# A change to a kernel

A Trainium2 kernel in raw Bass. Each change is traced through the code before it is run; then its result is given, and at the end why.

## The inputs

From the reference program:

~~~python
kernel_name = 'mk_adj_resnorm_d4_adj_r2_7730d7'
~~~

The reference program's inputs, by name, type and shape:

~~~text
x: float32 [8, 1024, 128]
adj: int32 [1024, 1024]
L0_gnn_Wq: float32 [128, 128]
L0_gnn_bq: float32 [128]
L0_gnn_Wk: float32 [128, 128]
L0_gnn_bk: float32 [128]
L0_gnn_Wv: float32 [128, 128]
L0_gnn_bv: float32 [128]
L0_gnn_Wo: float32 [128, 128]
L0_gnn_bo: float32 [128]
L0_gnn_gamma: float32 [128]
L0_gnn_beta: float32 [128]
L1_gnn_wq: float32 [128, 128]
L1_gnn_bq: float32 [128]
L1_gnn_wk: float32 [128, 128]
L1_gnn_bk: float32 [128]
L1_gnn_wv: float32 [128, 128]
L1_gnn_bv: float32 [128]
L1_gnn_wo: float32 [128, 128]
L1_gnn_bo: float32 [128]
L2_gnn_W: float32 [128, 128]
L2_gnn_a: float32 [256, 1]
L3_gnn_W: float32 [4, 128, 32]
L3_gnn_a: float32 [4, 64]
~~~

## The kernel

This version passes the check below. Parts that the changes do not touch are left out, as marked.

~~~python
from contextlib import ExitStack
import concourse.bass as bass
from concourse import mybir
F32 = mybir.dt.float32
F32R = mybir.dt.float32r
BF16 = mybir.dt.bfloat16
F16 = mybir.dt.float16
I32 = mybir.dt.int32
ALU = mybir.AluOpType
ACT = mybir.ActivationFunctionType
AX = mybir.AxisListType
P = 128
GRAPHS, NODES, F = 8, 1024, 128
BLOCKS = NODES // P
HALF = 512
IB = HALF // P
TILES = BLOCKS * 2
LAYERS = 4
HEADS = (4, 4, 1, 4)
WIDTH = tuple(F // h for h in HEADS)
UNITS = tuple(GRAPHS * h for h in HEADS)
UNIT0 = tuple(sum(UNITS[:n]) for n in range(LAYERS))
SHIFT0 = tuple(sum(UNITS[1:n]) for n in range(LAYERS))
BIG = 2.0 ** 100
LEAST = -(2.0 ** 66)
# ... lines 26 to 28 left out
SLOPE = 0.2
# ... lines 30 to 32 left out
UNROLL = 4
RING = 4
CREDIT = 32
SHIFT_CREDIT = 1
DEEP = 8
LAGS = (6, 6, 6, 6)
# ... lines 39 to 55 stand in the diff
    with ExitStack() as ctx:
        def sb(name, shape, dt=F32):
            return ctx.enter_context(nc.sbuf_tensor(name, shape, dt))
        def sem(name):
            return ctx.enter_context(nc.semaphore(name))
        ps = ctx.enter_context(nc.psum_tensor("ps", [P, 8, HALF], F32))
        pf = ps[:, :, :].rearrange("p b n -> p (b n)")
        x_d = nc.dram_tensor("x_d", (GRAPHS, P, BLOCKS, F), F32, kind="Internal").ap()
# ... lines 64 to 69 left out
        row_d = nc.dram_tensor("row_d", (4, GRAPHS * 8, NODES), F32, kind="Internal").ap()
# ... lines 71 to 73 left out
        ident_b = sb("ident_b", [P, P], BF16)
# ... lines 75 to 82 left out
        mask_n = sb("mask_n", [P, BLOCKS, NODES], BF16)
        mask_t = sb("mask_t", [P, BLOCKS, NODES], BF16)
        empty = sb("empty", [P, NODES], BF16)
        diag = sb("diag", [P, 2, BLOCKS, P], BF16)
        sel = sb("sel", [P, 3, P], F32R)
# ... lines 88 to 99 left out
        full = sb("full", [P, 2, NODES])
        part = sb("part", [P, 2, 2, 2, NODES], F32R)
        rowp = part[0:8, :, :, :, :].rearrange("p g a b n -> p g (a b) n")
# ... lines 103 to 107 left out
        qs = sb("qs", [P, UNROLL, NODES], F32R)
        ks = sb("ks", [P, UNROLL, NODES], F32R)
        vs = sb("vs", [P, UNROLL, BLOCKS * V3W], BF16)
        adj_i = vs[:, :, :].rearrange("p u n -> p (u n)").bitcast(I32)[:, 0:4 * NODES].rearrange(
# ... lines 112 to 124 stand in the diff
        nshift = sb("nshift", [P, 2, BLOCKS])
        shrow = sb("shrow", [BLOCKS, 2, P], F32R)
        rden = sb("rden", [P, 8])
        blk = work[:, :, :].rearrange("p t f -> p (t f)").rearrange("p (t d j) -> p j t d", d=32, j=BLOCKS)
# ... lines 129 to 137 left out
        s_diag = sem("s_diag")
# ... lines 139 to 145 left out
        s_rst = [sem("s_rst0"), sem("s_rst1")]
        s_chain_a = sem("s_chain_a")
        s_chain_b = sem("s_chain_b")
        s_carry = sem("s_carry")
        s_hchain = sem("s_hchain")
# ... lines 151 to 158 stand in the diff
        s_flip = sem("s_flip")
        s_lo = sem("s_lo")
        s_lo_dve = sem("s_lo_dve")
        s_av = sem("s_av")
        s_accfree = sem("s_accfree")
        s_chfree = sem("s_chfree")
        s_nsc = sem("s_nsc")
        s_nmax = sem("s_nmax")
        s_shcol = sem("s_shcol")
        s_shT = sem("s_shT")
        s_shift = sem("s_shift")
# ... lines 170 to 206 left out
        s_ev = {name: sem("s_" + name) for name in EVENTS}
        def ev(name, stage, b):
            assert stage in EVENTS[name]
            return 2 + GRAPHS * EVENTS[name].index(stage) + b
        def before(name, stage, b):
            if stage in EVENTS[name]:
                return 1 + GRAPHS * EVENTS[name].index(stage) + b
            return 1 + GRAPHS * sum(s < stage for s in EVENTS[name])
# ... lines 215 to 220 left out
        def rst_before(stage, h):
            return 16 + 16 * 4 * (GRAPHS // 2) * stage + h * (16 * 4)
        def stk_at(layer, n, u):
            return 16 * sum(LOADS[m] * UNITS[m] // UNROLL for m in range(layer)) + (u + 1) * (16 * LOADS[layer])
        def rowm_at(layer, n, u):
            return 16 * sum(ROWMS[m] * UNITS[m] // UNROLL for m in range(layer)) + (u + 1) * (16 * ROWMS[layer])
        def low_done(layer, u, s):
# ... lines 228 to 234 left out
            return (s_lo_dve if mine else s_lo), CREDIT + before_layer + u * per_body + done
        def wait_low(eng, layer, u, s):
            signal, value = low_done(layer, u, s)
            eng.wait_ge(signal, value)
        def take_low(eng, layer, u, s):
            T, r = CREDIT + TILES * UNIT0[layer] + u * (TILES * UNROLL) + s, s % DEEP
            eng.wait_ge(s_exp, T + 1)
# ... lines 242 to 247 stand in the diff
            return CREDIT + TILES * SHIFT0[2] + BLOCKS * (U - SHIFT0[2])
        def loop(eng, layer, body):
            n = UNITS[layer] // UNROLL
            body(0, True, False)
# ... lines 252 to 276 left out
        def _(sp):
# ... lines 278 to 288 left out
            def load_graph(stage, b, q, h):
                src = one(x_in if stage < 2 else x_d, b).rearrange("a p t f -> (a p) t f")
# ... lines 291 to 365 left out
            def store_last(stage, b, q):
                if stage:
                    sp.wait_ge(s_ev["xn"], ev("xn", stage, b))
# ... lines 369 to 371 left out
            def load_unit(layer, u, m):
                g, n = u * UNROLL + m, m % UNROLL
                count = 0
                def go(dst, src):
                    nonlocal count
                    count += 1
                    sp.dma_start(dst, src).then_inc(s_stk[n], 16)
                if layer < 2:
                    for r, (a, c) in enumerate(((0, 0), (0, 1), (1, 0), (1, 1))[:4 - layer]):
                        go(qs[32 * r:32 * r + 32, n, :].bitcast(F32), q_d[a, bass.ds(g * 32, 32)])
                        go(ks[32 * r:32 * r + 32, n, :].bitcast(F32), k_d[c, bass.ds(g * 32, 32)])
                    go(vs[:, n, 0:BLOCKS * V3], one(v_d, g).rearrange("a p n -> (a p) n"))
# ... lines 384 to 392 stand in the diff
                    if layer == 2:
                        go(vs[:, n, :], one(v2_d, g).rearrange("a p n -> (a p) n"))
                    else:
                        go(vs[:, n, 0:BLOCKS * V3], one(v_d, g).rearrange("a p n -> (a p) n"))
                        go(zs[:, n, :], one(sum_d, g).rearrange("a p n -> (a p) n"))
                assert count == LOADS[layer]
            def place_shift(layer, g, n):
                sp.wait_ge(s_shift, SHIFT_CREDIT + SHIFT0[layer] + g + 1)
                sp.dma_start(qs[96:97, n, :].bitcast(F32).rearrange("a (t p) -> a t p", p=P),
                             shrow[:, n % 2, :].bitcast(F32)).then_inc(s_rowm[n], 16)
            def store_output(layer, g, n):
                sp.wait_ge(s_out, UNIT0[layer] + g + 1)
# ... lines 405 to 410 left out
            def heads(layer):
# ... lines 412 to 444 left out
        def _(pool):
# ... lines 446 to 513 left out
            def heads(layer):
# ... lines 515 to 520 left out
                pool.wait_ge(s_av, CREDIT + TILES * (UNIT0[layer] + UNITS[layer]))
            node(0)
            heads(0)
            pool.memset(ks[96:97, :, :].bitcast(F32), 1.0).then_inc(s_krow, 1)
# ... lines 525 to 527 left out
            pool.memset(qs[:, :, :].bitcast(F32), 0.0).then_inc(s_zero, 1)
            node(2)
            heads(2)
            for k in range(2 * BLOCKS):
                d = (mask_n if k % 2 else mask_t)[:, k // 2, k // 2 * P:(k // 2 + 1) * P]
                pool.tensor_copy(d, diag[:, k % 2, k // 2, :]).then_inc(s_diag, 1)
            node(3)
            heads(3)
            node(4)
        @block.scalar
        def _(act):
# ... lines 539 to 545 stand in the diff
                    if stage in (1, 2):
                        act.wait_ge(s_ev["cT_ps"], ev("cT_ps", stage, b))
                        act.wait_ge(s_ev["y_ps"], before("y_ps", stage, b))
                        act.activation(cT[:, :], pf[:, 0:NODES], ACT.Copy).then_inc(s_ev["cT"], 1)
                    if stage in (3, 4):
                        act.wait_ge(s_ev["eneg"], ev("eneg", stage, b))
                        act.activation(neg[:, :, :], neg[:, :, :], ACT.Exp).then_inc(s_ev["eexp"], 1)
                def project(b, q, h):
                    if stage == 4:
                        return
                    act.wait_ge(s_ev["xT_ps"], ev("xT_ps", stage, b))
                    act.wait_ge(s_ev["v_ps"], before("v_ps", stage, b))
                    act.activation(xT[:, :], pf[:, 4 * HALF:6 * HALF], ACT.Copy).then_inc(s_ev["xT"], 1)
                    if stage < 2:
                        act.wait_ge(s_rst[q], rst_before(stage, h))
                        for w, name in enumerate("qk"):
                            act.wait_ge(s_ev[name + "_ps"], ev(name + "_ps", stage, b))
                            act.activation(part[:, q, w, 0, :], pf[:, (6 - 2 * w) * HALF:(8 - 2 * w) * HALF],
                                           ACT.Identity, bias=bcol[:, 2 * stage + w:2 * stage + w + 1]
                                           ).then_inc(s_ev[name], 1)
                        split_v(b)
                        return
                    n = 2 * HEADS[stage]
                    act.wait_ge(s_ev["w_ps"], ev("w_ps", stage, b))
# ... lines 570 to 577 stand in the diff
                    act.wait_ge(s_ev["vf"], ev("vf", stage, b))
                    act.wait_ge(s_pst, pst_before(stage, b))
                    act.activation(piece(0), f, ACT.Copy).then_inc(s_ev["v0"], 1)
# ... lines 581 to 618 stand in the diff
            heads(0)
            node(1)
            heads(1)
            node(2)
            heads(2)
            node(3)
            heads(3)
            node(4)
        @block.tensor
        def _(pe):
            for name in ("cT_ps", "y_ps", "xT_ps", "q_ps", "k_ps", "w_ps", "v_ps", "row_ps"):
                pe.sem_inc(s_ev[name], 1)
            pe.sem_inc(s_av, CREDIT)
# ... lines 632 to 635 left out
            def node(stage):
                def finish(b, q, h):
# ... lines 638 to 641 left out
                    if stage == 2:
                        pe.wait_ge(s_ev["col"], before("col", stage, b) - 1)
                    for it in range(BLOCKS):
                        mm = pe.transpose(pf[:, it * P:(it + 1) * P], cs[:, q, it, :], ident[:, :])
                    mm.then_inc(s_ev["cT_ps"], 1)
                    pe.wait_ge(s_ev["cT"], ev("cT", stage, b))
                    pe.wait_ge(s_ev["y"], before("y", stage, b))
                    pe.wait_ge(s_ev["vf"], before("vf", stage, b) - 1)
                    for it in range(BLOCKS):
                        mm = pe.matmul(pf[:, 2 * HALF + it * P:2 * HALF + (it + 1) * P],
                                       cT[:, it * P:(it + 1) * P], wo, start=True, stop=True)
                    mm.then_inc(s_ev["y_ps"], 1)
                def project(b, q, h):
# ... lines 655 to 661 stand in the diff
                        pe.wait_ge(s_ev["xn"], ev("xn", stage, b))
                    for it in range(BLOCKS):
                        mm = pe.transpose(pf[:, 4 * HALF + it * P:4 * HALF + (it + 1) * P], xn[:, q, it, :],
                                          ident[:, :])
                    mm.then_inc(s_ev["xT_ps"], 1)
                    pe.wait_ge(s_ev["xT"], ev("xT", stage, b))
                    if stage < 2:
                        for w, name in enumerate("qk"):
                            if w == 0:
                                pe.wait_ge(s_ev["q2"], before("q2", stage, b))
                            for c in range(2):
                                mm = pe.matmul(ps[:, 6 - 2 * w + c, :], wts[:, 4 * stage + w, :],
                                               xT[:, c * HALF:(c + 1) * HALF], start=True, stop=True)
                            mm.then_inc(s_ev[name + "_ps"], 1)
# ... lines 676 to 680 left out
                    for c in range(2):
                        mm = pe.matmul(ps[:, 6 + c, :], wv, xT[:, c * HALF:(c + 1) * HALF],
# ... lines 683 to 690 left out
                    for it in range(BLOCKS):
                        mm = pe.matmul(ps[:, 0, it * n:(it + 1) * n], full[:, 0, it * P:(it + 1) * P], a,
                                       start=True, stop=True)
                    mm.then_inc(s_ev["row_ps"], 1)
                def project_v(b, wv):
                    pe.wait_ge(s_ev["vf"], before("vf", stage, b))
                    if stage in (1, 2):
                        latest = isinstance(b, int) and b == GRAPHS - 1
                        pe.wait_ge(s_ev["y"], ev("y", stage, b) + (0 if latest else 1))
                    for it in range(BLOCKS):
                        mm = pe.matmul(pf[:, 2 * HALF + it * P:2 * HALF + (it + 1) * P],
                                       xT[:, it * P:(it + 1) * P], wv, start=True, stop=True)
                    mm.then_inc(s_ev["v_ps"], 1)
                graphs(pe, finish, project)
            def heads(layer):
# ... lines 706 to 715 stand in the diff
                    pe.wait_ge(s_nmax, CREDIT + TILES * U + k - 1)
                    if k == 3:
                        pe.wait_ge(s_shift, SHIFT_CREDIT + U)
                    cut = slice(c * HALF, (c + 1) * HALF)
                    pe.matmul(bank, qs[0:96, n, it * P:(it + 1) * P], ks[0:96, n, cut],
                              start=True, stop=True).then_inc(s_nsc, 1)
                def turn_shift(n, U, taken=0):
# ... lines 723 to 730 stand in the diff
                        return CREDIT + TILES * UNIT0[layer] + u * (TILES * UNROLL) + s
                    def scores(s):
                        n, tt = s // TILES, s % TILES
                        c, j = tt // BLOCKS, tt % BLOCKS
                        cut, blk_j = slice(c * HALF, (c + 1) * HALF), slice(j * P, (j + 1) * P)
                        T = tile_value(s)
                        if tt == 0:
# ... lines 738 to 740 left out
                        if layer < 2:
                            bank = ps[:, s % RING, :]
                            if layer == 0:
                                if not (first and s < RING):
                                    pe.wait_ge(s_p, T - CREDIT - RING + 1)
                                mm = pe.matmul(bank, ks[:, n, blk_j], qs[:, n, cut], start=True, stop=True)
                            else:
                                pe.wait_ge(s_exp, T - RING + 1)
                                pe.matmul(bank, ident_b[:, :], mask_t[:, j, cut], start=True, stop=False)
# ... lines 750 to 766 stand in the diff
                        H = CREDIT + 2 * UNIT0[layer] + u * (2 * UNROLL) + s // BLOCKS
                        T = tile_value(s)
                        if layer == 0:
                            if j % 2 == 0:
                                pe.wait_ge(s_chfree, CREDIT + u * (TILES // 2 * UNROLL) + s // 2 - 1)
                        elif j == 0:
                            pe.wait_ge(s_accfree, H - (0 if layer == 2 else 1) - 2 * UNITS[0])
                        wait_low(pe, layer, u, s)
                        for it in range(IB):
                            if layer == 1:
# ... lines 777 to 779 left out
                                mm = pe.matmul(ps[:, 6 + c, at_a:at_a + 66], plo[:, r, it * P:(it + 1) * P],
                                               vs[:, n, at_v:at_v + 66], start=False, stop=True,
                                               skip_group_check=True)
# ... lines 783 to 792 left out
                            for h, half in enumerate((phi, plo)):
                                for v in range(3 - h):
                                    at = (j * 3 + v) * width
                                    mm = pe.matmul(acc, half[:, r, it * P:(it + 1) * P], vs[:, n, at:at + width],
                                                   start=opens and h == 0 and v == 0, stop=h == 1 and v == 1,
                                                   skip_group_check=True)
                            if layer == 3 and j == BLOCKS - 1:
                                at_i = c * HALF + it * P
                                for v in range(3):
                                    mm = pe.matmul(acc, empty[:, at_i:at_i + P], zs[:, n, v * 33:(v + 1) * 33],
                                                   start=False, stop=v == 2, skip_group_check=True)
                        mm.then_inc(s_av, 1)
                    total, lag = TILES * UNROLL, LAGS[layer]
                    for s in range(total + (lag if last else 0)):
                        n = s // TILES
                        tt = s % TILES
                        U = SHIFT0[layer] + u * UNROLL + n
# ... lines 810 to 828 stand in the diff
                                top_scores((n + 1) % UNROLL, tt + TILES - MAX_AT, U + 1)
# ... lines 830 to 856 stand in the diff
            node(1)
            pe.wait_ge(s_krow, 1)
            pe.wait_ge(s_flip, 1)
            heads(1)
            node(2)
            pe.wait_ge(s_mask, 4 * BLOCKS)
            pe.wait_ge(s_diag, 4 * BLOCKS)
            heads(2)
            node(3)
            pe.wait_ge(s_diag, 6 * BLOCKS)
            pe.wait_ge(s_ev["row"], ev("row", 3, GRAPHS - 1))
            for c in range(2):
                for j in range(BLOCKS):
                    mm = pe.matmul(ps[:, 4 + c, :], ones_b[:, :], mask_t[:, j, c * HALF:(c + 1) * HALF],
                                   start=j == 0, stop=j == BLOCKS - 1)
            mm.then_inc(s_cnt, 1)
            pe.wait_ge(s_empty, 1)
            heads(3)
        @block.vector
        def _(dve):
            for name in ("y", "eneg", "var", "var0", "xn", "col", "q2", "k2", "row2", "vf", "vsum", "vs"):
                dve.sem_inc(s_ev[name], 1)
            dve.sem_inc(s_shift, SHIFT_CREDIT)
            for s in (s_lo_dve, s_nmax, s_accfree, s_chfree):
                dve.sem_inc(s, CREDIT)
# ... lines 882 to 902 left out
            def node(stage):
                state = {}
                def link(ins):
                    state["n"] += 1
                    ins.then_inc(state["signal"], 1)
                    dve.wait_ge(state["signal"], state["base"] + state["n"])
# ... lines 909 to 912 left out
                def row(k):
# ... lines 914 to 969 left out
                def project(b, q, h):
# ... lines 971 to 983 left out
                    dve.wait_ge(s_rst[q], rst_before(stage, h))
                    if stage < 2:
                        for w, name in enumerate("qk"):
                            dve.wait_ge(s_ev[name], ev(name, stage, b))
                            dve.scalar_tensor_tensor(
                                part[:, q, w, 1, :], pf[:, (6 - 2 * w) * HALF:(8 - 2 * w) * HALF],
                                bcol[:, 2 * stage + w:2 * stage + w + 1], part[:, q, w, 0, :].bitcast(F32),
                                ALU.add, ALU.subtract).then_inc(s_ev[name + "2"], 1)
# ... lines 992 to 994 left out
                    if stage == 2:
                        make_masks(b, q, h)
                    n = 2 * HEADS[stage]
                    dve.wait_ge(s_pst, pst_before(stage, b))
# ... lines 999 to 1011 stand in the diff
                        link(dve.tensor_tensor(zf, zf, z(0), ALU.subtract))
                        link(dve.tensor_copy(z(1), zf))
                        dve.tensor_tensor(z(2), zf, z(1), ALU.subtract).then_inc(s_ev["vs"], 1)
                    end(CHAIN_B)
                graphs(dve, finish, project)
            def heads(layer):
                width = WIDTH[layer]
                per = HCHAIN[layer]
                chain0 = sum(HCHAIN[m] * UNITS[m] // UNROLL for m in range(layer))
                state = {}
                def link(ins):
                    state["n"] += 1
# ... lines 1024 to 1052 stand in the diff
                            dve.wait_ge(s_nmax, max_count(U + 1))
                        return
                    dve.wait_ge(s_nmax, CREDIT + TILES * U + k)
                    it, c = k // 2, k % 2
                    dve.wait_ge(s_nsc, TILES * U + k + 1)
                    dve.sem_inc(s_carry, 1)
                    dve.tensor_tensor_reduce(junk[:, 0:HALF], ps[:, 4 + c, :], mask_n[:, it, c * HALF:(c + 1) * HALF],
                                             1.0, LOWEST, ALU.add, ALU.max,
                                             accum_out=top[:, it, c:c + 1]).then_inc(s_nmax, 1)
                    if k == TILES - 1:
                        dve.wait_ge(s_nmax, CREDIT + TILES * U + TILES)
                def body(u, first, last):
# ... lines 1065 to 1068 left out
                    def tile_value(s):
                        return CREDIT + TILES * UNIT0[layer] + u * (TILES * UNROLL) + s
                    def settle(s):
                        T, r = tile_value(s), s % RING
                        if layer == 0:
                            c, j = s // BLOCKS % 2, s % BLOCKS
                            dve.wait_ge(s_score, T - CREDIT + 1)
                            dve.wait_ge(s_exp, T - RING + 1)
                            dve.scalar_tensor_tensor(arg[:, r, :], ps[:, r, :], -0.5,
                                                     mask_t[:, j, c * HALF:(c + 1) * HALF], ALU.max, ALU.min
# ... lines 1079 to 1091 stand in the diff
                    def blocks_done(s):
                        n, tt = s // TILES, s % TILES
                        c, j = tt // BLOCKS, tt % BLOCKS
                        acc = ps[:, 6 + s // 2 % 2, 0:2 * IB * 33].rearrange("p (a d) -> p a d", d=33)
                        dve.wait_ge(s_av, tile_value(s) + 1)
                        dve.wait_ge(s_chfree, CREDIT + u * (TILES // 2 * UNROLL) + s // 2)
                        link(dve.reciprocal(rden[:, 0:2 * IB], acc[:, :, 32]))
                        dve.tensor_tensor(blk[:, j - 1:j + 1, :, :],
                                          acc[:, :, 0:32].rearrange("p (j t) d -> p j t d", j=2),
                                          rden[:, 0:2 * IB].rearrange("p (j t) -> p j t", j=2).unsqueeze(3
                                          ).to_broadcast([P, 2, IB, 32]), ALU.mult).then_inc(s_chfree, 1)
                        if j == BLOCKS - 1:
                            dve.wait_ge(s_chfree, CREDIT + u * (TILES // 2 * UNROLL) + s // 2 + 1)
# ... lines 1105 to 1115 left out
                    def half_done(s):
                        n, tt = s // TILES, s % TILES
# ... lines 1118 to 1123 left out
                        for m, (bank, blocks) in enumerate(banks):
# ... lines 1125 to 1133 left out
                            link(dve.tensor_tensor(
                                outp[:, n % 2, at:at + blocks * width].rearrange("p (t d) -> p t d", d=width),
                                acc[:, :, 0:width],
                                rden[:, 0:blocks].unsqueeze(2).to_broadcast([P, blocks, width]), ALU.mult))
                        dve.sem_inc(s_accfree, 1)
                        if c == 1:
# ... lines 1140 to 1146 stand in the diff
                            take_low(dve, layer, u, low)
                        n = s // TILES
# ... lines 1149 to 1166 stand in the diff
                                blocks_done(e)
                            if layer and e % BLOCKS == BLOCKS - 1:
                                half_done(e)
                    want = per - (HPRE[layer] if last else 0) + HLEFT[layer] * (last - first)
# ... lines 1171 to 1183 stand in the diff
            heads(0)
            dve.wait_ge(s_p, TILES * UNITS[0])
            dve.tensor_scalar(mask_t[:, :, :], mask_t[:, :, :], 0.5, BIG, ALU.subtract, ALU.mult
                              ).then_inc(s_flip, 1)
            node(1)
            heads(1)
# ... lines 1190 to 1229 left out
~~~

## The check

Each version is built for the chip and then run in the instruction-level simulator with its race detector on. The run must end, and the outputs must be finite and agree with the reference within bounds. A version can fail by a data race, a semaphore race, a deadlock, NaN or inf, wrong values, a read of memory that it has not written, or a refusal by the build. The simulator fills memory that was never written with NaN and refuses most reads of bytes that still belong to an earlier tile.

## Change 1, to the kernel above

~~~diff
--- before.py
+++ after.py
@@ -39,17 +39,19 @@
 LOW_LAG = 2
 MAX_AT = 8
 TURN_AT = (None, 11, 9, 9)
-TURN_BANK = (None, 5, 3, 3)
+ROWS_AT = (None, 11, 10, 10)
+TURN_BANK = (None, 5, 4, 4)
+RELU_AT = ((), (), (1, 3), (1, 3))
 DVE_LOW = ((), (3,), (), ())
 V3 = 3 * 33
 V3W = 3 * 129
-LOADS = (9, 7, 9, 10)
+LOADS = (9, 7, 7, 8)
 ROWMS = (0, 1, 1, 1)
 CHAIN_A = (0, 9, 3, 4, 4)
-CHAIN_B = (0, 0, 4, 7)
-HCHAIN = (36, 36, 64, 40)
+CHAIN_B = (0, 0, 0, 3)
+HCHAIN = (36, 32, 52, 28)
 HLEFT = (4, 4, 6, 3)
-HPRE = (0, 1, 4, 4)
+HPRE = (0, 0, 1, 1)
 NODE_LOADS = (1, 5, 5, 2, 5)
 PART_STORES = (1, 1, 2, 3)
 def build(nc, t):
@@ -112,13 +114,14 @@
             "p (k n) -> p k n", n=NODES)
         zs = sb("zs", [P, UNROLL, V3], BF16)
         cols = sb("cols", [P, UNROLL, 2, BLOCKS])
-        colx = sb("colx", [P, UNROLL, BLOCKS])
+        colx = sb("colx", [P, UNROLL, 3, BLOCKS])
         prob = xc[:, :, :, :].rearrange("p a t f -> p (a t f)").rearrange("p (r n) -> p r n", n=HALF)
         arg = cv[:, :, :].rearrange("p a n -> p (a n)").rearrange("p (r n) -> p r n", n=HALF)
         phi = xc[:, :, :, :].rearrange("p a t f -> p (a t f)").bitcast(BF16).rearrange(
             "p (r n w) -> p r n w", n=HALF, w=2)[:, :, :, 1]
         plo = xg[:, :, :].rearrange("p a n -> p (a n)").bitcast(F16).rearrange("p (r n) -> p r n", n=HALF)
-        si8 = full[:, 0, :]
+        sj = ks[:, :, :].bitcast(F32)
+        si8 = part[:, :, :, :, :].rearrange("p g a b n -> p (g a b) n").bitcast(F32)[:, 0:UNROLL, :]
         junk = full[:, 1, :].bitcast(BF16)[:, 0:NODES]
         top = sb("top", [P, BLOCKS, 2])
         shift = sb("shift", [P, 3, BLOCKS])
@@ -151,8 +154,8 @@
         s_stk = [sem(f"s_stk{n}") for n in range(UNROLL)]
         s_rowm = [sem(f"s_rowm{n}") for n in range(UNROLL)]
         s_colx = sem("s_colx")
-        s_si = sem("s_si")
-        s_si8 = sem("s_si8")
+        s_relu = sem("s_relu")
+        s_open = sem("s_open")
         s_score = sem("s_score")
         s_exp = sem("s_exp")
         s_p = sem("s_p")
@@ -242,6 +245,12 @@
             eng.wait_ge(s_av, T - DEEP + 1)
             eng.tensor_tensor(plo[:, r, :], prob[:, r, :], phi[:, r, :], ALU.subtract
                               ).then_inc(low_done(layer, u, s)[0], 1)
+        def settled_before(layer, u, s):
+            if layer == 0:
+                return u * (TILES * UNROLL) + s
+            return TILES * UNITS[0] + TILES // 2 * (UNIT0[layer] - UNIT0[2]) + u * (TILES // 2 * UNROLL) + s // 2
+        def arg_at(layer, s):
+            return s % RING if layer == 0 else s // 2 % RING
         def stored_before(layer, u, n):
             return 16 + 8 * UNIT0[layer] + u * (8 * UNROLL) + n // 2 * 16
         def max_count(U):
@@ -384,9 +393,9 @@
                 else:
                     heads = HEADS[layer]
                     r = g * 8 if heads == 1 else (u + m // UNROLL) * 8 + n
+                    go(sj[:, n, :], row_d[0, bass.ds(r + heads, 1)].to_broadcast([P, NODES]))
+                    go(si8[:, n, :], row_d[1, bass.ds(r, 1)].to_broadcast([P, NODES]))
                     for k in range(2):
-                        go(qs[k:k + 1, n, :].bitcast(F32), row_d[k, bass.ds(r, 1)])
-                        go(qs[32 + k:33 + k, n, :].bitcast(F32), row_d[k, bass.ds(r + heads, 1)])
                         go(qs[64 + k:65 + k, n, :].bitcast(F32), row_d[2 + k, bass.ds(r, 1)])
                     for k in range(2):
                         go(cols[:, n, k, :], one(col_d, r + k * heads).rearrange("a p t -> (a p) t"))
@@ -539,7 +548,6 @@
             for name in ("cT", "eexp", "xT", "q", "k", "w", "row", "v0", "v1"):
                 act.sem_inc(s_ev[name], 1)
             act.sem_inc(s_exp, CREDIT)
-            act.sem_inc(s_si8, CREDIT)
             act.wait_ge(s_const, 16 * 22)
             def node(stage):
                 def finish(b, q, h):
@@ -570,8 +578,11 @@
                     act.wait_ge(s_ev["row_ps"], before("row_ps", stage, b))
                     act.activation(full[:, 0, :], pf[:, 6 * HALF:8 * HALF], ACT.Copy).then_inc(s_ev["w"], 1)
                     act.wait_ge(s_ev["row_ps"], ev("row_ps", stage, b))
-                    act.wait_ge(s_ev["row2"], before("row2", stage, b))
-                    act.activation(full[0:n, 1, :], pf[0:n, 4 * HALF:6 * HALF], ACT.Copy).then_inc(s_ev["row"], 1)
+                    act.wait_ge(s_rst[q], rst_before(stage, h))
+                    r = pf[0:n, 4 * HALF:6 * HALF]
+                    act.activation(rowp[0:n, q, 0, :].bitcast(F32), r, ACT.Copy)
+                    act.activation(rowp[0:n, q, 1, :].bitcast(F32), r, ACT.Copy, scale=1.0 - SLOPE)
+                    act.activation(rowp[0:n, q, 2, :], r, ACT.Copy, scale=SLOPE).then_inc(s_ev["row"], 1)
                     split_v(b)
                 def split_v(b):
                     piece, f = v_parts(stage)
@@ -581,38 +592,50 @@
                     act.wait_ge(s_ev["vr"], ev("vr", stage, b))
                     act.activation(piece(1), f, ACT.Copy).then_inc(s_ev["v1"], 1)
                 graphs(act, finish, project)
+            def first_relu(layer):
+                act.wait_ge(s_stk[0], stk_at(layer, 0, 0))
+                act.wait_ge(s_colx, UNIT0[layer] - UNIT0[2] + 1)
+                act.activation(ps[:, 1, :], si8[:, 0, 0:HALF], ACT.Relu, bias=colx[:, 0, 1, 1:2]).then_inc(s_relu, 1)
             def heads(layer):
                 def body(u, first, last):
                     def tile_value(s):
                         return CREDIT + TILES * UNIT0[layer] + u * (TILES * UNROLL) + s
                     def p_at(s):
-                        return tile_value(s) - CREDIT + 1 - (TILES * UNITS[1] if layer > 1 else 0)
-                    def scale_i(s):
-                        n, c = s // TILES, s // BLOCKS % 2
-                        act.wait_ge(s_si, 2 * (UNIT0[layer] - UNIT0[2]) + u * (2 * UNROLL) + s // BLOCKS + 1)
-                        act.wait_ge(s_p, p_at(s - BLOCKS - 1))
-                        act.activation(si8[:, c * HALF:(c + 1) * HALF], ps[:, 2 + c, :], ACT.Copy,
-                                       scale=1.0 - SLOPE).then_inc(s_si8, 1)
+                        return settled_before(layer, u, s) + 1
+                    def relu(s):
+                        n, c, j = s // TILES, s // BLOCKS % 2, s % BLOCKS
+                        slot = n % UNROLL
+                        if s % TILES == RELU_AT[layer][0]:
+                            act.wait_ge(s_stk[slot], stk_at(layer, slot, u + n // UNROLL))
+                            act.wait_ge(s_colx, UNIT0[layer] - UNIT0[2] + u * UNROLL + n + 1)
+                        act.wait_ge(s_exp, tile_value(s) - RING + 1)
+                        act.activation(ps[:, s % RING, :], si8[:, slot, c * HALF:(c + 1) * HALF], ACT.Relu,
+                                       bias=colx[:, slot, 1, j:j + 1]).then_inc(s_relu, 1)
                     def exps(s):
                         T, r = tile_value(s), s % DEEP
                         if layer == 1:
                             src, more = ps[:, r % RING, :], dict(scale=SCALE)
                             act.wait_ge(s_score, T - CREDIT + 1)
+                        elif s % RING in RELU_AT[layer]:
+                            act.wait_ge(s_score, T - CREDIT + 1)
+                            n, j = s // TILES, s % BLOCKS
+                            src, more = ps[:, s % RING, :], dict(bias=colx[:, n, 2, j:j + 1])
                         else:
                             act.wait_ge(s_p, p_at(s))
                             n, j = s // TILES, s % BLOCKS
-                            src, more = arg[:, r % RING, :], dict(bias=cols[:, n, 1, j:j + 1])
+                            src, more = arg[:, arg_at(layer, s), :], dict(bias=cols[:, n, 1, j:j + 1])
                             if layer == 0:
                                 more = dict(scale=2.0 * CLIP, bias=lift[:, 0:1])
                         act.wait_ge(s_av, T - DEEP + 1)
                         act.activation(prob[:, r, :], src, ACT.Exp, **more).then_inc(s_exp, 1)
                     total = TILES * UNROLL
                     for s in range(total):
-                        if layer > 1 and s == 0:
-                            scale_i(0)
-                        if layer > 1 and s % BLOCKS == BLOCKS - 1 and s + 1 < total:
-                            scale_i(s + 1)
+                        if s % RING in RELU_AT[layer] and not (last and s + 2 >= total):
+                            relu(s + 2)
                         exps(s)
+                if layer > 1:
+                    act.wait_ge(s_open, 2 * layer - 2)
+                    first_relu(layer)
                 loop(act, layer, body)
             act.wait_ge(s_fill, 10)
             node(0)
@@ -655,7 +678,7 @@
                     if stage < 2:
                         pe.wait_ge(s_ev["k2"], before("k2", stage, b))
                     else:
-                        pe.wait_ge(s_ev["row"], before("row", stage, b))
+                        pe.wait_ge(s_ev["row2"], before("row2", stage, b))
                     if stage == 0:
                         pe.wait_ge(s_load[q], load_at(stage, h))
                     else:
@@ -706,10 +729,6 @@
                 width = WIDTH[layer] + 1
                 def unit_ready(n, u):
                     pe.wait_ge(s_stk[n], stk_at(layer, n, u))
-                def spread(n, c, U):
-                    pe.wait_ge(s_nmax, max_count(U))
-                    pe.matmul(ps[:, 4 + c, :], sel[0:64, 1, :], qs[0:64, n, c * HALF:(c + 1) * HALF],
-                              start=True, stop=True).then_inc(s_nsc, 1)
                 def top_scores(n, k, U):
                     it, c = k // 2, k % 2
                     bank = ps[:, 4 + k % 2, :]
@@ -723,8 +742,6 @@
                     pe.wait_ge(s_shcol, U + 1)
                     if layer == 1:
                         pe.wait_ge(s_nmax, CREDIT + TILES * (U + 1) + taken)
-                    if layer > 1:
-                        pe.wait_ge(s_si8, CREDIT + 2 * (U - SHIFT0[2]))
                     pe.transpose(ps[0:BLOCKS, TURN_BANK[layer], 0:P], nshift[:, n % 2, :], ident[:, :]).then_inc(s_shT, 1)
                 def body(u, first, last):
                     def tile_value(s):
@@ -750,17 +767,19 @@
                                 mm = pe.matmul(bank, ks[0:97, n, blk_j], qs[0:97, n, cut],
                                                start=False, stop=True)
                         else:
-                            pe.wait_ge(s_p, T - 1 - CREDIT - TILES * UNITS[1])
-                            bank = ps[:, s % 2, :]
-                            pe.matmul(bank, ident_b[:, :], mask_t[:, j, cut], start=True, stop=False)
-                            mm = pe.matmul(bank, sel[:, 2, :], qs[:, n, cut], start=False, stop=True)
+                            bank = ps[:, s % RING, :]
+                            if s % RING in RELU_AT[layer]:
+                                pe.wait_ge(s_relu, settled_before(layer, u, s) - TILES * UNITS[0] + 1)
+                                pe.matmul(bank, ident_b[:, :], mask_t[:, j, cut], start=False, stop=False,
+                                          skip_group_check=True)
+                            else:
+                                if not (first and s < RING):
+                                    pe.wait_ge(s_p, settled_before(layer, u, s - RING) + 1)
+                                pe.matmul(bank, ident_b[:, :], mask_t[:, j, cut], start=True, stop=False,
+                                          skip_group_check=True)
+                            mm = pe.matmul(bank, sel[:, 2, :], qs[:, n, cut], start=False, stop=True,
+                                           skip_group_check=True)
                         mm.then_inc(s_score, 1)
-                    def spread_i(s):
-                        n, c = s // TILES, s // BLOCKS % 2
-                        pe.wait_ge(s_shift, SHIFT_CREDIT + SHIFT0[layer] + u * UNROLL + n + 1)
-                        pe.wait_ge(s_si8, CREDIT + 2 * (UNIT0[layer] - UNIT0[2]) + u * (2 * UNROLL) + s // BLOCKS - 1)
-                        pe.matmul(ps[:, 2 + c, :], sel[0:64, 0, :], qs[0:64, n, c * HALF:(c + 1) * HALF],
-                                  start=True, stop=True).then_inc(s_si, 1)
                     def weigh(s):
                         n, tt, r = s // TILES % UNROLL, s % TILES, s % DEEP
                         c, j = tt // BLOCKS, tt % BLOCKS
@@ -810,19 +829,12 @@
                         shifts = layer and s < total
                         next_one, one_after = not (last and n == UNROLL - 1), not (last and n >= UNROLL - 2)
                         if s < total:
-                            if layer > 1 and s == 0:
-                                unit_ready(0, u)
-                                spread_i(0)
                             scores(s)
-                            if layer > 1 and s % BLOCKS == BLOCKS - 3 and s + 3 < total:
-                                if s % TILES > BLOCKS:
-                                    unit_ready(n + 1, u)
-                                spread_i(s + 3)
                             if shifts and next_one and tt == TURN_AT[layer]:
                                 turn_shift((n + 1) % UNROLL, U + 1, 2 if one_after else 0)
                         if s >= lag or not first:
                             weigh(s - lag)
-                        if shifts and one_after and tt == BLOCKS - 3:
+                        if layer == 1 and shifts and one_after and tt == BLOCKS - 3:
                             unit_ready((n + 2) % UNROLL, u + (n + 2) // UNROLL)
                         if layer == 1 and shifts:
                             if tt < MAX_AT and next_one:
@@ -830,27 +842,21 @@
                             if tt >= MAX_AT and one_after:
                                 for k in {TURN_AT[1]: (), TURN_AT[1] + 1: (3, 4)}.get(tt, (tt - MAX_AT,)):
                                     top_scores((n + 2) % UNROLL, k, U + 2)
-                        if layer > 1 and shifts and one_after and tt == BLOCKS:
-                            spread((n + 2) % UNROLL, 0, U + 2)
-                            spread((n + 2) % UNROLL, 1, U + 2)
                 if layer:
                     U = SHIFT0[layer]
-                    unit_ready(0, 0)
-                    if layer > 1:
-                        spread(0, 0, U)
-                        spread(0, 1, U)
-                    else:
+                    if layer == 1:
+                        unit_ready(0, 0)
                         for k in range(TILES):
                             top_scores(0, k, U)
                     turn_shift(0, U)
-                    unit_ready(1, 0)
-                    if layer > 1:
-                        spread(1, 0, U + 1)
-                        spread(1, 1, U + 1)
-                    else:
+                    if layer == 1:
+                        unit_ready(1, 0)
                         pe.wait_ge(s_shift, SHIFT_CREDIT + U + 1)
                         for k in range(TILES - MAX_AT):
                             top_scores(1, k, U + 1)
+                    for bank in RELU_AT[layer]:
+                        pe.matmul(ps[:, bank, :], ident_b[:, :], mask_t[:, 0, 0:HALF], start=True, stop=True,
+                                  skip_group_check=True).then_inc(s_open, 1)
                 loop(pe, layer, body)
             node(0)
             heads(0)
@@ -999,13 +1005,9 @@
                     dve.wait_ge(s_ev["row"], ev("row", stage, b))
                     done("col", b, dve.tensor_copy(
                         colp[:, 0:n, :], ps[:, 0, 0:BLOCKS * n].rearrange("p (t r) -> p r t", r=n)))
-                    r = full[0:n, 1, :]
-                    link(dve.tensor_copy(rowp[0:n, q, 0, :], r))
-                    link(dve.tensor_tensor(rowp[0:n, q, 1, :], r, rowp[0:n, q, 0, :].bitcast(F32), ALU.subtract))
-                    link(dve.tensor_scalar(r, r, SLOPE, None, ALU.mult))
-                    link(dve.tensor_copy(rowp[0:n, q, 2, :], r))
-                    dve.tensor_tensor(rowp[0:n, q, 3, :], r, rowp[0:n, q, 2, :].bitcast(F32), ALU.subtract
-                                      ).then_inc(s_ev["row2"], 1)
+                    dve.scalar_tensor_tensor(rowp[0:n, q, 3, :], pf[0:n, 4 * HALF:6 * HALF], SLOPE,
+                                             rowp[0:n, q, 2, :].bitcast(F32), ALU.mult, ALU.subtract
+                                             ).then_inc(s_ev["row2"], 1)
                     if stage == 3:
                         z, zf = (lambda s: vsumb[:, :, s, 0:32]), vsum[:, :].rearrange("p (h d) -> p h d", h=4)
                         link(dve.tensor_copy(z(0), zf))
@@ -1024,29 +1026,31 @@
                     ins.then_inc(s_hchain, 1)
                     dve.wait_ge(s_hchain, state["base"] + state["n"])
                 def find_shift(n, U):
-                    M, z, l = shift[:, 0, :], shift[:, 1, :], shift[:, 2, :]
+                    m = nshift[:, n % 2, :]
                     if layer == 1:
-                        link(dve.tensor_reduce(M, top[:, :, :], AX.X, ALU.max))
-                        dve.tensor_scalar(nshift[:, n % 2, :], M, LEAST, -1.0, ALU.max, ALU.mult
-                                          ).then_inc(s_shcol, 1)
+                        dve.scalar_tensor_tensor(m, top[:, :, 0], LEAST, top[:, :, 1], ALU.max, ALU.max
+                                                 ).then_inc(s_shcol, 1)
+                        dve.wait_ge(s_shcol, U + 1)
                     else:
-                        link(dve.tensor_tensor(z, top[:, :, 0], cols[:, n, 0, :], ALU.add))
-                        link(dve.tensor_scalar(z, z, LEAST, None, ALU.max))
-                        link(dve.tensor_scalar(l, z, SLOPE, None, ALU.mult))
-                        link(dve.tensor_tensor(l, z, l, ALU.max))
-                        dve.tensor_scalar(nshift[:, n % 2, :], l, -1.0, None, ALU.mult).then_inc(s_shcol, 1)
-                        dve.tensor_scalar(colx[:, n, :], cols[:, n, 1, :], SLOPE - 1.0, None, ALU.mult
-                                          ).then_inc(s_colx, 1)
+                        z, col = shift[:, 0, :], cols[:, n, 1, :]
+                        link(dve.scalar_tensor_tensor(z, top[:, :, 0], LEAST, cols[:, n, 0, :], ALU.max, ALU.add))
+                        dve.scalar_tensor_tensor(m, z, SLOPE, z, ALU.mult, ALU.max).then_inc(s_shcol, 1)
+                        dve.scalar_tensor_tensor(colx[:, n, 0, :], col, SLOPE, col, ALU.mult, ALU.subtract)
+                        dve.scalar_tensor_tensor(colx[:, n, 1, :], col, -SLOPE, col, ALU.mult, ALU.add)
+                        dve.scalar_tensor_tensor(colx[:, n, 2, :], col, SLOPE - 1.0, col, ALU.mult, ALU.add
+                                                 ).then_inc(s_colx, 1)
                         dve.wait_ge(s_colx, U - SHIFT0[2] + 1)
                 def shift_rows(n, U):
                     dve.wait_ge(s_shT, U + 1)
-                    dve.tensor_copy(shrow[:, n % 2, :], ps[0:BLOCKS, TURN_BANK[layer], 0:P]).then_inc(s_shift, 1)
-                def take_max(k, U):
+                    dve.tensor_scalar(shrow[:, n % 2, :], ps[0:BLOCKS, TURN_BANK[layer], 0:P], -1.0, None, ALU.mult
+                                      ).then_inc(s_shift, 1)
+                def take_max(k, U, n=None, u=None):
                     if layer > 1:
                         dve.wait_ge(s_nmax, max_count(U) + k)
-                        dve.wait_ge(s_nsc, (TILES - 2) * SHIFT0[2] + 2 * U + 2)
+                        if k == 0:
+                            dve.wait_ge(s_stk[n], stk_at(layer, n, u))
                         dve.sem_inc(s_carry, 1)
-                        dve.tensor_tensor_reduce(junk[:, :], pf[:, 4 * HALF:6 * HALF], mask_n[:, k, :],
+                        dve.tensor_tensor_reduce(junk[:, :], sj[:, n, :], mask_n[:, k, :],
                                                  1.0, LOWEST, ALU.add, ALU.max,
                                                  accum_out=top[:, k, 0:1]).then_inc(s_nmax, 1)
                         if k == BLOCKS - 1:
@@ -1079,13 +1083,10 @@
                                                      ).then_inc(s_p, 1)
                         else:
                             n, c, j = s // TILES, s // BLOCKS % 2, s % BLOCKS
-                            if j == 0:
-                                dve.wait_ge(s_si8, CREDIT + 2 * (UNIT0[layer] - UNIT0[2]) + u * (2 * UNROLL)
-                                            + s // BLOCKS + 1)
                             dve.wait_ge(s_score, T - CREDIT + 1)
-                            dve.wait_ge(s_exp, T - RING + 1)
-                            dve.scalar_tensor_tensor(arg[:, r, :], si8[:, c * HALF:(c + 1) * HALF],
-                                                     colx[:, n, j:j + 1], ps[:, s % 2, :], ALU.max, ALU.add
+                            dve.wait_ge(s_exp, T - 2 * RING + 1)
+                            dve.scalar_tensor_tensor(arg[:, arg_at(layer, s), :], si8[:, n, c * HALF:(c + 1) * HALF],
+                                                     colx[:, n, 0, j:j + 1], ps[:, s % RING, :], ALU.max, ALU.add
                                                      ).then_inc(s_p, 1)
                     def out_free(n):
                         dve.wait_ge(s_ctx[n % 2], stored_before(layer, u, n))
@@ -1140,7 +1141,7 @@
                             dve.sem_inc(s_out, 1)
                     total, lag = TILES * UNROLL, LAGS[layer]
                     for s in range(total + (lag + 1 if last else 0)):
-                        if s < total and layer != 1:
+                        if s < total and layer != 1 and s % RING not in RELU_AT[layer]:
                             settle(s)
                         low = s - LOW_LAG
                         if low < total and (low >= 0 or not first) and low % RING in DVE_LOW[layer]:
@@ -1149,18 +1150,22 @@
                         if layer and s < total:
                             tt, U = s % TILES, SHIFT0[layer] + u * UNROLL + n
                             next_one, one_after = not (last and n == UNROLL - 1), not (last and n >= UNROLL - 2)
-                            if tt == TURN_AT[layer] and next_one:
+                            if tt == ROWS_AT[layer] and next_one:
                                 shift_rows((n + 1) % UNROLL, U + 1)
-                            if layer == 1 and tt <= MAX_AT and next_one:
-                                take_max(tt + TILES - MAX_AT - 1, U + 1)
-                            if layer > 1 and tt < MAX_AT and tt % 2 and next_one:
-                                take_max(tt // 2 + BLOCKS // 2, U + 1)
-                            if tt == MAX_AT and next_one:
+                            if layer == 1:
+                                if tt <= MAX_AT and next_one:
+                                    take_max(tt + TILES - MAX_AT - 1, U + 1)
+                                if tt == MAX_AT and next_one:
+                                    find_shift((n + 1) % UNROLL, U + 1)
+                                if tt > MAX_AT and one_after:
+                                    take_max(tt - MAX_AT - 1, U + 2)
+                            elif tt % 2:
+                                if tt < 4 and next_one:
+                                    take_max(BLOCKS - 2 + tt // 2, U + 1, (n + 1) % UNROLL)
+                                if tt > 4 and one_after:
+                                    take_max(tt // 2 - 2, U + 2, (n + 2) % UNROLL, u + (n + 2) // UNROLL)
+                            elif tt == 4 and next_one:
                                 find_shift((n + 1) % UNROLL, U + 1)
-                            if layer == 1 and tt > MAX_AT and one_after:
-                                take_max(tt - MAX_AT - 1, U + 2)
-                            if layer > 1 and tt > MAX_AT and tt % 2 and one_after:
-                                take_max(tt // 2 - BLOCKS // 2, U + 2)
                         e = s - lag - 1
                         if e >= 0 or not first:
                             if layer == 0 and e % 2:
@@ -1171,13 +1176,15 @@
                     assert state["n"] == want, (layer, first, last, state["n"], want)
                 if layer:
                     state["n"], state["base"] = 0, chain0
+                    if layer > 1:
+                        dve.wait_ge(s_diag, 2 * layer * BLOCKS)
                     dve.wait_ge(s_stk[0], stk_at(layer, 0, 0))
                     for k in range(TILES if layer == 1 else BLOCKS):
-                        take_max(k, SHIFT0[layer])
+                        take_max(k, SHIFT0[layer], 0, 0)
                     find_shift(0, SHIFT0[layer])
                     shift_rows(0, SHIFT0[layer])
-                    for k in range(TILES - MAX_AT - 1 if layer == 1 else BLOCKS // 2):
-                        take_max(k, SHIFT0[layer] + 1)
+                    for k in range(TILES - MAX_AT - 1 if layer == 1 else BLOCKS - 2):
+                        take_max(k, SHIFT0[layer] + 1, 1, 0)
                     assert state["n"] == HPRE[layer]
                 loop(dve, layer, body)
             node(0)
~~~

### Trace

1. Hunks in order.
 - Constants: `ROWS_AT`, `TURN_BANK` (banks 5, 4, 4), `RELU_AT` (banks 1, 3), counts in `LOADS`, `CHAIN_B`, `HCHAIN`, `HPRE`.
 - Buffers: `colx` gains three planes; `sj` views `ks`; `si8` views the g=0 half of `part`.
 - Semaphores: `s_si`, `s_si8` give way to `s_relu`, `s_open`.
 - Helpers: `settled_before`, `arg_at`.
 - SP: broadcast row loads into `sj`, `si8`.
 - ACT: row split into `rowp`, `relu`, `first_relu`, new `exps`.
 - PE: `row2` wait, `spread` and `spread_i` removed, scores in banks 0 to 3, opening matmuls.
 - DVE: one `row2` op, new `find_shift`, negation in `shift_rows`, `take_max` from `sj`, settles on even tiles.

2. Counts. Layer 2 loads are sj, si8, two qs, two cols and vs, so 7; layer 3 adds zs, so 8. Row chaining loses four links: 4 to 0, and 7 to 3 with the three z links remaining. Layer 1 `find_shift` has no link, so 36-4=32. Layers 2 and 3 go from four links to one: 64-12=52, 40-12=28. `HPRE` is 0, 1, 1, matching the prelude's single `find_shift`. The counts agree.

3. Arithmetic. ACT writes r, 0.8r and rounded 0.2r; DVE writes the remainder, and `row2` follows `row`. `colx` holds -0.8c, 0.8c and 0.2c. Even tiles give max(0.8si, -0.8sj) + 0.2si - shift + mask, with bias sj. Odd tiles give relu(0.8si + 0.8sj) + 0.2si - shift + mask, with bias 0.2sj. Both equal the leaky relu less the shift. `nshift` now holds +m, and `shift_rows` multiplies by -1.0 for layer 1 too. Signs close.

4. Does accumulating onto an ACT-written bank keep the relu? The Trainium skill's PSUM page says ACT writes leave the written bits alone and a matmul without the first flag adds where they are set. The openers use `start=True` on banks 1 and 3, whole width, 128 partitions, setting those bits. Scores there use `start=False` twice. Banks 0 and 2 use `start=True`, which clears only their own bank. `act.wait_ge(s_open, 2 * layer - 2)` wants 2, then 4; two openers per layer deliver exactly that before any relu. Bits stay set through the layer.

5. Relu counts. `first_relu` is s=1, slot 0, j=1. At s=1 the loop issues relu(3); at s=15 relu(17); at s=63 relu(65), slot 0, c=0, j=1, with u+1 in the stk wait and `u*4+5` in the colx wait. The last body skips only 65. Per layer with two bodies: 1+32+31=64. PE at s=1 waits for 1, at s=63 for 32, and layer 3 starts from 64. Matches.

6. Bank reuse. relu(s+2) waits for exp s-2, already queued earlier on ACT, so no self-block. Even tile s waits for settle s-4: at s=4, `512+2-2+1`=513, the first settle. With u=1, s=0 uses -4//2=-2, the earlier body's s=60 settle, correctly. `arg` slots go s//2%4; settle waits `T-8+1`, the exp of s-8, the last user. Settle increments `s_p` eight times a unit, as counted.

7. Is removing the diff's `unit_ready` calls from PE in layers 2 and 3 a race on qs, vs, zs? `turn_shift` waits `s_shcol` at U+1, which DVE raises after `dve.wait_ge(s_stk[n], stk_at(layer, n, u))` at k=0 for that same slot. PE is ordered after the loads through DVE. ACT waits on `s_stk[slot]` and `s_colx` itself at the first relu of each unit.

8. DVE maxima: the prelude takes k=0..7 for unit 0 and 0..5 for unit 1. In the loop, tt=1,3 take 6,7; tt=4 finds the shift; tt=5..15 odd take 0..5 of the unit after. The linked read of `top` finishes before tt=5 overwrites it. tt=9 transposes to bank 4 and tt=10 reads it. The next transpose waits for the next `s_shcol`, issued on DVE after that read. Banks 4 and 5 have no other printed use in these head loops.

9. Removed `s_nsc` wait: it carried PE's mask wait to DVE. `dve.wait_ge(s_diag, 2 * layer * BLOCKS)` is 32, then 48, the same diag thresholds as PE's. The mask writer and Pool's own wait are among left-out lines; Pool's 16 diagonal copies after layer 2 are printed and covered by 48.

10. Could DVE's stk wait at tt=5 hang? The removed PE `unit_ready` sat at the same tt=5 for the same unit n+2, and DVE could not settle tile 6 without PE. Up to there DVE had no step-5 accumulator work (e=-2), so SP's loads need nothing newly blocked. At PE step s, weigh(s-6) may wait for half_done(s-7), which DVE does at step s after scores(s) only. relu(s) precedes exps(s-2), so scores(s) is reachable. No cycle.

11. Aliases. `part` g=0 is `rowp` for q=0: loading it needs the row stores finished, and the same load reads `row_d`; SP's wait is left out. Stage 3 ACT writes to `rowp` come after a `row_ps` that depends on DVE's node work, after DVE's last settle. Reloading a slot follows use through relu, score, exp and av. `ks` is last read by PE in layer 1, and Pool's qs zeroing follows that layer's work; SP's wait is left out. `junk` no longer shares bytes with a row copy, since ACT's write of `full[0:n, 1, :]` is gone.

12. Node rows. ACT waits `s_rst[q]` before writing, as DVE still does. PE's wait for `row2` covers DVE's later read of banks 4 and 5, and `row2` implies `row`. The two ACT writes without increments precede a signalled one; the PSUM page gives ScalarE a strict FIFO queue. The new DVE op has one PSUM input and one SBUF input, which is legal. ACT's relu writes fp32 to PSUM, also legal.

13. Space: only `colx` grows, from 128 to 384 bytes per partition; the total cannot be formed.

14. Nothing printed fails. The riskiest access is ACT's relu preloaded in banks 1 and 3 under accumulating matmuls; the openers with `s_open`, and PE's `s_relu` wait, close it. The residual risk is in left-out SP waits for the reused `part` and `ks`. A pass is expected.

Verdict before the run: it passes the check (chance of passing: 80 in 100).

### Result

The version failed with a data race.

~~~text
PsumBankConflict: PSUM bank conflict (core 0): DVE READ(ps) and the earlier PE WRITE(ps) both use PSUM bank 4, partitions 0-31, and nothing orders them: the earlier instruction is PE instruction #20268 and engine DVE is only synchronized with PE instructions through #20266.
Prior Instruction I-20251 :  PE Matmult out=[dt.float32@ps_set+2048:[[4096, 128], [1, 512]]] in=[dt.bfloat16@mask_t_set+1024:[[8192, 128], [1, 512]], dt.bfloat16@ones_b_set:[[128, 128], [1, 128]]] start_tensor_calc=False stop_tensor_calc=False tile_size=(128, 128) tile_position=(0, 0) 
Current Instruction I-30538 : DVE TensorScalarPtr wait:S[s_col]>=17 out=[dt.float32r@part_set+7168:[[8192, 8], [1, 1024]]] in=[dt.float32@ps_set+2048:[[4096, 8], [1, 1024]], 0.2, dt.float32@part_set+6144:[[8192, 8], [1, 1024]]] op0=AluOpType.mult reverse0=False op1=AluOpType.subtract reverse1=False apply_transpose=False is_tensor_scalar_addr=False is_scalar_tensor_tensor=True is_tensor_tensor_scan=False negate_second_output=False  update:S[s_row2]++1
~~~

## Trying a fix

The message sets DVE's read of bank 4 against a PE write there. The DVE side is the new scalar_tensor_tensor: output part_set+7168 is q=1 of rowp plane 3, scalar 0.2, and s_col>=17 is stage 3, b=7. The PE side, from ones_b and mask_t, is the count matmul after node(3). It waits only for ev("row", 3, GRAPHS - 1), which ACT raises after its three copies. Before the change only ACT read those banks; now DVE reads them again, starting after that same "row". Step 12 credits PE's row2 wait, but that stands inside project and covers no matmul after the last graph. The count matmuls must wait for row2 at b=7, value 17, which also implies row. After node(2), turn_shift writes bank 4 behind s_shcol, raised by DVE later, so that place holds.

~~~diff
--- before.py
+++ after.py
@@ -871,5 +871,5 @@
             node(3)
             pe.wait_ge(s_diag, 6 * BLOCKS)
-            pe.wait_ge(s_ev["row"], ev("row", 3, GRAPHS - 1))
+            pe.wait_ge(s_ev["row2"], ev("row2", 3, GRAPHS - 1))
             for c in range(2):
                 for j in range(BLOCKS):
~~~

DVE raises row2 on the very instruction that reads banks 4 and 5, after waiting for ACT's row, so the count matmuls follow both readers. One initial credit and eight graphs in each of two stages give 17, the value waited for. That DVE step needs no count matmul, so no cycle is added. Layer 3 lies beyond the point reached; its mask, si8 and opener ordering mirrors layer 2, yet a hidden fault or a left-out line remains the main risk. Chance of passing: 84 in 100.

The patched version passed the check.

The run confirms that waiting for `row2` cures the race, by ordering the count matmuls after DVE's last read; it was not run on a chip. The patch gives up their overlap with that read. The cause's "Before the change only ACT read those banks" is false: `take_max` read `pf[:, 4 * HALF:6 * HALF]` too; the row values were ACT's alone. The count matmuls also wait for `s_diag`, which says nothing of DVE's read. The value 17 rests on left-out `EVENTS`, so it is likely.

## Why change 1 failed

The Trainium skill's PSUM page forbids two engines in one bank and quadrant at once. Before the change DVE took the row from SBUF, `r = full[0:n, 1, :]`, after ACT's copy, so `row` meant that the row values in PSUM were free. On a chip (not run) the result can be wrong: colliding reads return wrong data, and a late read could return products of the count matmuls.

The trace in hindsight. Step 12 went wrong: "PE's wait for `row2` covers DVE's later read of banks 4 and 5". The wait in `project`, `before("row2", stage, b)`, protects the read only from the next graph's matmuls, and after the last graph of stage 3 no further `project` follows. The block between `node(3)` and `heads(3)` is printed in full; step 9 compared its `s_diag` threshold, but no step looked at its `row` wait or its writes. Step 8 confined its search to "these head loops" and so passed over `ps[:, 4 + c, :]` in that block. Listing every wait on `row` once the DVE operand had moved from `full` to `pf` would have shown one still left behind.

Step 12's use of ScalarE's FIFO queue for the two unsignalled ACT writes is not what failed: the patched version keeps those lines. Of the row planes, the DVE operation reads only the third, whose write carries the increment. Step 14's "Nothing printed fails" was therefore false, and its residual risk pointed at SP instead of PE.

To carry over. When a consumer is moved from an SBUF copy to the PSUM bank itself, find every later writer of that bank, including one-off blocks between loops, and check that it is ordered after the new last reader, directly or through another wait, and not only after the old copy.
